# A change to a kernel

A Trainium2 kernel in raw Bass. Each change is traced through the code before it is run; then its result is given, and at the end why.

## The inputs

From the reference program:

~~~python
kernel_name = 'mk_pixart_resid_d1_seqx_r8_b65e8d'
~~~

The reference program's inputs, by name, type and shape:

~~~text
x: float32 [4, 512, 128]
ctx_1024: float32 [4, 77, 128]
condB_tau: float32 [4]
fside_BxS2_0: float32 [4, 77]
L0_xcond_Wq: float32 [128, 128]
L0_xcond_bq: float32 [128]
L0_xcond_Wk: float32 [128, 128]
L0_xcond_bk: float32 [128]
L0_xcond_Wv: float32 [128, 128]
L0_xcond_bv: float32 [128]
L0_xcond_Wo: float32 [128, 128]
L0_xcond_bo: float32 [128]
L0_ffn_expert_sel: float32 [64, 128]
L0_ffn_keys: float32 [64, 128, 128]
L0_ffn_values: float32 [64, 128, 128]
~~~

## The kernel

This version passes the check below. Parts that the changes do not touch are left out, as marked.

~~~python
from contextlib import ExitStack
import concourse.bass as bass
from concourse import mybir
F32 = mybir.dt.float32
BF16 = mybir.dt.bfloat16
F32R = mybir.dt.float32r
I32 = mybir.dt.int32
U32 = mybir.dt.uint32
ALU = mybir.AluOpType
ACT = mybir.ActivationFunctionType
AX = mybir.AxisListType
P = 128
B, L, D = 4, 512, 128
S = 77
H, E = 16, 8
HG = 4
NG = H // HG
# ... lines 18 to 23 left out
T = L // P
NT = B * T
NE, TOPK = 64, 4
GROUP = (2, 2)
FIRST = [sum(GROUP[:i]) for i in range(len(GROUP) + 1)]
TG = [T * g for g in GROUP]
# ... lines 30 to 38 stand in the diff
def block_kernel(nc, x, ctx_in, tau, fside, Wq, bq, Wk, bk, Wv, bv, Wo, bo, esel, keys, values, out, xs, ys):
    xf = x.rearrange("b l d -> (b l) d")
    of = out.rearrange("b l d -> (b l) d")
    with ExitStack() as stack:
        def sb(name, shape, dt=F32):
            return stack.enter_context(nc.sbuf_tensor(name, shape, dt))
        def sem(name):
            return stack.enter_context(nc.semaphore(name))
# ... lines 47 to 61 left out
        ident = sb("ident", [P, P])
        identb = sb("identb", [P, P], BF16)
        onesf = sb("onesf", [P, P])
        onesb = sb("onesb", [P, P], BF16)
        tri = sb("tri", [P, P], BF16)
# ... lines 67 to 72 left out
        pidx = sb("pidx", [P, 1], I32)
        pint = sb("pint", [P, 5], I32)
        pflt = sb("pflt", [P, 5])
        hrow = sb("hrow", [P, HG])
        hmask = sb("hmask", [P, HG])
        isd0 = sb("isd0", [P, 1])
# ... lines 79 to 86 stand in the diff
        st1 = sb("st1", [P, T, 6])
        mv1 = sb("mv1", [P, T, 2])
        ve1 = sb("ve1", [P, T])
        rs1 = sb("rs1", [P, T])
        xn1 = sb("xn1", [P, T, D])
        xnT = sb("xnT", [P, L])
        qf = xnT
# ... lines 94 to 108 left out
        ex = sb("ex", [P, T, NE])
        wv = sb("wv", [P, T, NE])
# ... lines 111 to 113 left out
        rgate = sb("rgate", [P, T, TOPK])
        gates = sb("gates", [P, NT * TOPK])
        OH = sb("OH", [P, max(TG), TOPK, NE], BF16)
# ... lines 117 to 129 stand in the diff
        pt1 = PT[1][:].rearrange("p v l -> p (v l)")
        o = 0
# ... lines 132 to 135 left out
        sel_nat = pt1[0:NE, o:o + D]
        o += D
        KTf = pt1[:, o:o + NG * B * S].rearrange("p (g r) -> p g r", g=NG)
        o += NG * B * S
        tau_rep, delta_bc, dl, d3 = [pt1[:, o + j * B * S:o + (j + 1) * B * S] for j in range(4)]
# ... lines 141 to 148 stand in the diff
            free += [used[:, t * TOPK * D:(t + 1) * TOPK * D] for t in range(used.shape[1] // (TOPK * D))]
        gb = [place.rearrange("p (j d) -> p j d", d=D) for place in free[0:NT]]
        room = [pt1[:, j * CH * P:(j + 1) * CH * P] for j in range(NU)]
        room += [pt0[:, j * CH * P:(j + 1) * CH * P] for j in range(NU - 2, NU)]
        xg = [room[k].rearrange("p (a d) -> p a d", a=CH) for k in range(UN)]
        xT, ke, hT, yb = room[4:6], room[6:8], room[8:10], room[10:12]
        ot = [xn1[:, k, :] for k in range(2)]
        psA = stack.enter_context(nc.psum_tensor("psA", [P, NG, 512], F32))
        psB = [stack.enter_context(nc.psum_tensor(f"psB{k}", [P, 512], F32)) for k in range(2)]
# ... lines 158 to 164 left out
        zeroed = [sem(f"zeroed{g}") for g in range(len(GROUP))]
        scattered = [sem(f"scattered{g}") for g in range(len(GROUP))]
# ... lines 167 to 171 left out
        ident_set = sem("ident_set")
        identb_set = sem("identb_set")
        tri_set = sem("tri_set")
        small_set = sem("small_set")
# ... lines 176 to 243 left out
        xn2_done = sem("xn2_done")
# ... lines 245 to 255 left out
        mask_done = sem("mask_done")
        route_ps = sem("route_ps")
        cnt_done = sem("cnt_done")
        shift_done = sem("shift_done")
# ... lines 260 to 274 stand in the diff
        g_h_sb = sem("g_h_sb")
        g_k_sb = sem("g_k_sb")
# ... lines 277 to 279 left out
        xg_in = [sem(f"xg_in{k}") for k in range(UN)]
        y_out = [sem(f"y_out{k}") for k in range(2)]
        gb_in = [sem(f"gb_in{k}") for k in range(NT)]
        o_out = [sem(f"o_out{k}") for k in range(2)]
        def at(m, d=0):
            return m[0] + (m[1] + d)
        def numbers(engine, m, chunks):
            _, vals = nc.values_load_multi_w_load_instructions(
                etab[0:1, bass.ds(at(m) * CH, chunks * CH)], engines=(engine,), min_val=0, max_val=NE - 1,
                skip_runtime_bounds_check_because="the table's values are capped where it is written")
# ... lines 290 to 300 stand in the diff
            xv = xf.rearrange("(t p) d -> p t d", p=P)
            sp.dma_start(x_sb[:, 0:T], xv[:, 0:T]).then_inc(x0_in, 16)
            sp.dma_start(w_nat[:, 1], Wk).then_inc(w_in, 16)
            sp.dma_start(ctx_nat, ctx_in.rearrange("b s d -> s b d")).then_inc(w_in, 16)
            for j, w in ((0, Wq), (2, Wv), (3, Wo)):
                sp.dma_start(w_nat[:, j], w).then_inc(w_in, 16)
            sp.dma_start(x_sb[:, T:NT], xv[:, T:NT]).then_inc(x_in, 16)
            sp.dma_start(sel_nat, esel).then_inc(late_in, 16)
            with nc.allow_non_contiguous_dma(reason="broadcast rows, small"):
                sp.dma_start(bv_bc[:], bv.rearrange("(a d) -> a d", a=1).broadcast_to([P, D])).then_inc(late_in, 16)
                sp.dma_start(bo_bc[:], bo.rearrange("(a d) -> a d", a=1).broadcast_to([P, D])).then_inc(late_in, 16)
            sp.wait_ge(zero_set, 1)
            zr = P * ZW
            half = CAP[0] * P // zr
            for j in range(half):
                sp.dma_start(xs[j * zr:(j + 1) * zr, :].rearrange("(p r) d -> p (r d)", p=P), zero[:]).then_inc(zeroed[0], 16)
            sp.dma_start(keys_sb[:], keys.rearrange("e d k -> d e k")).then_inc(k_in, 16)
            sp.dma_start(vals_sb[:], values.rearrange("e k v -> k e v")).then_inc(v_in, 16)
            for j in range(half, TILE0[-1] * P // zr):
                sp.dma_start(xs[j * zr:(j + 1) * zr, :].rearrange("(p r) d -> p (r d)", p=P), zero[:]).then_inc(zeroed[1], 16)
            sp.wait_ge(o_ps, 2 * B)
            for g in range(len(GROUP)):
                sp.wait_ge(scattered[g], 16 * TG[g] * TOPK)
                if g == 0:
                    for k in range(UN):
                        load_rows(sp, (0, k), k)
                    lo = 0
                else:
                    for k in range(UN):
                        m = TILE0[g] // CH - UN + k
                        sp.wait_ge(g_xT_ps, m + 1)
                        load_rows(sp, (0, m + UN), k)
                        store_rows(sp, (0, m), k % 2)
                    lo = TILE0[g] // CH
                hi = TILE0[g + 1] // CH - UN
                with sp.Fori(lo // UN, hi // UN) as r:
                    for k in range(UN):
                        sp.wait_ge(g_xT_ps, r * UN + (k + 1))
# ... lines 339 to 342 left out
            with sp.Fori(0, NT // 2) as r:
                t0 = r * 2
                for k in range(2):
                    sp.wait_ge(acc_done, t0 * TOPK + (k + 1) * TOPK)
                    sp.dma_start(of[bass.ds((t0 + k) * P, P), :], ot[k]).then_inc(o_out[k], 16)
            for k in range(2):
                sp.wait_ge(o_out[k], 16 * NT // 2)
        @block.gpsimd
        def _(pool):
            g = nc.gpsimd
            g.memset(onesf[:], 1.0).then_inc(ones_set, 1)
            g.memset(onev[:], 1.0).then_inc(ones_set, 1)
            g.memset(onesb[:], 1.0).then_inc(ones_set, 1)
# ... lines 356 to 362 stand in the diff
            g.memset(mhalf[:], -0.5).then_inc(small_set, 1)
            pool.wait_ge(ones_set, 3)
            g.affine_select(out=ident[:], in_=onesf[:], pattern=[[-1, P]], compare_op=ALU.is_equal, fill=0.0,
                            base=0, channel_multiplier=1).then_inc(ident_set, 1)
            g.memset(ctxT[:, :, R:RP], 0.0).then_inc(ctxT_zeroed, 1)
            g.affine_select(out=identb[:], in_=onesb[:], pattern=[[-1, P]], compare_op=ALU.is_equal, fill=0.0,
                            base=0, channel_multiplier=1).then_inc(identb_set, 1)
# ... lines 370 to 373 left out
            g.tensor_copy(selq[:, :, 0:2, :], eye.broadcast_to([P, NG, 2, HR])).then_inc(selq_set, 1)
# ... lines 375 to 378 left out
            pool.wait_ge(negm_zeroed, 1)
            g.memset(negm[:, :, 2 * HG:2 * HG + 2], 1.0).then_inc(negm_zeroed, 1)
# ... lines 381 to 387 stand in the diff
                pool.wait_ge(hmask_set, 2)
                if n >= 2:
                    pool.wait_ge(b_ps, NU * (n - 1))
                for gi in range(NG):
                    g.tensor_tensor(Ks[k][:, gi, 0:R].rearrange("p (h s) -> p h s", h=HG),
                                    K3[:, gi, n:n + 1, :].bitcast(F32).broadcast_to([P, HG, S]),
                                    hmask[:].rearrange("p h -> p h ()").broadcast_to([P, HG, S]), ALU.mult)
# ... lines 395 to 400 left out
            def rstd(n, ve, rs, eps, done):
                pool.wait_ge(eps, n + 1)
                g.tensor_tensor(rs[:], ve[:], mhalf[:], ALU.pow).then_inc(done, 1)
            def add_bo(n):
                pool.wait_ge(xn1_ready, n + 1)
                pool.wait_ge(late_in, 16 * 4)
                g.tensor_tensor(x_sb[:, n * T:(n + 1) * T, :], x_sb[:, n * T:(n + 1) * T, :],
                                bo_bc[:].rearrange("p d -> p () d").broadcast_to([P, T, D]), ALU.add
                                ).then_inc(xb_ready, 1)
            scatters = []
            def scatter(count):
                for _ in range(min(count, len(scatters))):
# ... lines 413 to 423 stand in the diff
                    pool.wait_ge(o_ps, 2 * b)
                for p in range(NG // 2):
                    for a in range(2):
                        cols = slice((2 * p + a) * HR, (2 * p + a + 1) * HR)
                        v0, tail = UP * p + 2 * a, UP * p + UP - 1
                        g.tensor_tensor(Vb[:, v0:v0 + 2, a, :].rearrange("p c (h e) -> p c h e", h=HG),
                                        vt[:, b, 0:2, cols].rearrange("p c (h e) -> p c h e", h=HG),
                                        vmask[:, 0:2, :].rearrange("p c h -> p c h ()").broadcast_to([P, 2, HG, E]),
                                        ALU.mult)
                        ins = g.tensor_tensor(Vb[:, tail:tail + 1, a, :].rearrange("p c (h e) -> p c h e", h=HG),
                                              vt[:, b, 2:3, cols].rearrange("p c (h e) -> p c h e", h=HG),
# ... lines 435 to 441 stand in the diff
            g.affine_select(out=vm1[:], in_=onev[:, 0, :], pattern=[[-S, HG]], compare_op=ALU.is_ge, fill=0.0,
                            base=P + P // 2, channel_multiplier=1).then_inc(vm1_set, 1)
            pool.wait_ge(vm0_set, 1)
            g.affine_select(out=vmask[:, 0:3], in_=vm0[:], pattern=[[-P, 3], [S, HG]], compare_op=ALU.is_ge, fill=0.0,
                            base=S - 1, channel_multiplier=-1).then_inc(vmask_set, 1)
            pool.wait_ge(vm1_set, 1)
            g.affine_select(out=vm2[:], in_=vm1[:], pattern=[[S, HG]], compare_op=ALU.is_ge, fill=0.0,
                            base=S - 1 - P - P // 2, channel_multiplier=-1).then_inc(vm2_set, 1)
            pool.wait_ge(vm2_set, 1)
            g.affine_select(out=vmask[:, 3], in_=vm2[:], pattern=[[0, HG]], compare_op=ALU.is_ge, fill=0.0,
                            base=-(P // 2), channel_multiplier=1).then_inc(vmask_set, 1)
# ... lines 453 to 470 left out
            for n in range(B + 2):
                if 2 <= n + 1 < B:
# ... lines 473 to 494 stand in the diff
        @block.scalar
        def _(act):
            a = nc.scalar
            with nc.allow_non_contiguous_dma(reason="bias columns and broadcast rows, small"):
                for r in range(3):
                    act.dma_start(bkS[r * HR:(r + 1) * HR, :], bk.rearrange("(g p) -> p g", p=HR)).then_inc(b_in, 16)
                act.dma_start(tau_bc[:], tau.rearrange("(a d) -> a d", a=1).broadcast_to([P, B])).then_inc(b_in, 16)
                act.dma_start(delta_bc.rearrange("p (b s) -> p b s", b=B),
                              fside.rearrange("(a b) s -> a b s", a=1).broadcast_to([P, B, S])).then_inc(b_in, 16)
                act.dma_start(bq_col[:], bq.rearrange("(p a) -> p a", a=1)).then_inc(late_in, 16)
            act.wait_ge(wT_ps, 1)
            a.copy(wT[:, 0], psB[0][:, 0:D]).then_inc(wT_sb, 1)
            a.copy(wT[:, 2:4].rearrange("p j d -> p (j d)"), psB[0][:, 2 * D:4 * D]).then_inc(wT_sb, 1)
            act.wait_ge(late_in, 16 * 4)
            def copy_xnT(n):
# ... lines 510 to 512 left out
                a.copy(xnT[:], psA[:, NG - 1, :]).then_inc(xnT_sb, 1)
            def copy_q(n):
# ... lines 515 to 517 left out
                a.activation(qh[:], psA[:, 2, :], ACT.Identity, bias=bq_col[:, 0:1]).then_inc(qh_sb, 1)
                a.activation(qf[:], psA[:, 2, :], ACT.Identity, bias=bq_col[:, 0:1]).then_inc(qf_sb, 1)
            def copy_stack(n, k):
                act.wait_ge(isd0_set, 2)
                for gi in range(NG):
                    act.wait_ge(stack_ps, NG * n + gi + 1)
                    a.activation(qs[k][:, gi, :], psA[:, gi, :], ACT.Identity, bias=isd0[:, 0:1]).then_inc(stack_sb, 1)
# ... lines 525 to 596 left out
            def copy_gxT(m, k):
                act.wait_ge(g_xT_ps, at(m, 1))
                a.copy(xT[k], psA[:, k, :]).then_inc(g_xT_sb, 1)
            def stage_keys(m, k, es):
                for j in range(CH):
                    ins = a.copy(ke[k][:, j * P:(j + 1) * P], keys_sb[:, bass.ds(es[j], 1), :].rearrange("p a d -> p (a d)"))
                ins.then_inc(g_k_sb, 1)
            act.wait_ge(etab_done, 1)
            act.wait_ge(k_in, 16)
            with act.Fori(0, NCH // UN) as r:
                es = numbers(mybir.EngineType.Activation, (r * UN, 0), UN)
                for u in range(UN):
                    copy_gxT((r * UN, u), u % 2)
                    stage_keys((r * UN, u), u % 2, es[u])
        @block.vector
        def _(dve):
            v = nc.vector
            v.memset(zero[:], 0.0).then_inc(zero_set, 1)
            dve.wait_ge(iota_set, 4)
            v.tensor_scalar(pint[:, 0:1], pidx[:], 3, 3, ALU.logical_shift_right, ALU.bitwise_and).then_inc(pint_set, 1)
            v.tensor_scalar(pint[:, 1:2], pidx[:], 31, None, ALU.bitwise_and).then_inc(pint_set, 1)
            v.tensor_scalar(pint[:, 2:3], pidx[:], 3, None, ALU.bitwise_and).then_inc(pint_set, 1)
            v.tensor_scalar(pint[:, 3:4], pidx[:], 1, 15, ALU.logical_shift_right, ALU.bitwise_and).then_inc(pint_set, 1)
# ... lines 620 to 622 left out
            v.tensor_scalar(isd[:], pflt[:, 3:4], float(HG), None, ALU.is_equal).then_inc(isd_set, 1)
            v.memset(isd0[0:3 * HR], 0.0).then_inc(isd0_set, 1)
            v.tensor_scalar(isd0[3 * HR:P], pflt[3 * HR:P, 3:4], float(HG), None, ALU.is_equal).then_inc(isd0_set, 1)
            v.tensor_scalar(rm[:, 0:1], pflt[:, 1:2], float(2 * HG), None, ALU.is_equal).then_inc(rm_set, 1)
            v.tensor_scalar(rm[:, 1:2], pflt[:, 1:2], float(2 * HG + 1), None, ALU.is_equal).then_inc(rm_set, 1)
# ... lines 628 to 636 left out
            def ln_aggr(n, st, mv, ve, stats, aggr, eps):
# ... lines 638 to 642 left out
                v.tensor_scalar(ve[:], mv[:, :, 1:2].rearrange("p t a -> p (t a)"), EPS, None, ALU.add).then_inc(eps, 1)
            def ln_apply(n, src, dst, mv, rs, aggr, rstd_sem, done):
# ... lines 645 to 674 left out
            def split_max(n, k):
# ... lines 676 to 681 left out
                v.scalar_tensor_tensor(out=negm[:, :, HG:2 * HG], in0=m, scalar=-1.0, in1=negm[:, :, 0:HG],
                                       op0=ALU.mult, op1=ALU.subtract).then_inc(split_lo, 1)
            def normalise(n):
# ... lines 685 to 687 left out
                v.tensor_tensor(aT[:], aT[:], rden[:], ALU.mult).then_inc(att_done, 1)
            def residual(n):
                dve.wait_ge(y_ps, n + 1)
                dve.wait_ge(xb_ready, n + 1)
                v.tensor_tensor(x1_sb[:, bass.ds(n * T, T), :], psM[:].rearrange("p (t d) -> p t d", t=T),
                                x_sb[:, bass.ds(n * T, T), :],
                                ALU.add).then_inc(x1_done, 1)
# ... lines 695 to 700 left out
            def choose(n):
                dve.wait_ge(ex_done, n + 1)
                v.tensor_scalar(wv[:], ex[:], -1.0, -1.0, ALU.mult, ALU.add).then_inc(w_done, 1)
                dve.wait_ge(w_done, n + 1)
                for t in range(T):
                    ins = v.max(top[:, t, :], wv[:, t, :])
                ins.then_inc(top_done, 1)
                dve.wait_ge(top_done, n + 1)
                for t in range(T):
                    ins = v.max_index(tidx[:, t, :], top[:, t, :], wv[:, t, :])
                ins.then_inc(idx_done, 1)
                v.reciprocal(rgate[:], top[:, :, 0:TOPK]).then_inc(rgate_done, 1)
# ... lines 713 to 723 stand in the diff
                dve.wait_ge(oh_done, n + 1)
                with nc.allow_low_precision(reason="sums of 0 and 1, at most 1: exact"):
                    v.tensor_reduce(mask[:, t0:t0 + T, :], OH[:, t0:t0 + T].rearrange("p t k e -> p t e k"), AX.X,
                                    ALU.add).then_inc(mask_done, 1)
# ... lines 728 to 777 stand in the diff
            v.tensor_copy(wkS, psB[1][:, 0:D].rearrange("p (g c) -> p g () c", g=NG).broadcast_to([P, NG, 3, HR])
                          ).then_inc(wkS_set, 1)
            dve.wait_ge(ctxT_ps, 1)
            v.tensor_copy(ctxT[:, :, 0:S], psM[:, 0:B * S].rearrange("p (b s) -> p b s", b=B)).then_inc(ctxT_sb, 1)
            v.tensor_copy(ctxT[:, :, S:R].rearrange("p b (h s) -> p b h s", h=HG - 1),
                          psM[:, 0:B * S].rearrange("p (b s) -> p b () s", b=B).broadcast_to([P, B, HG - 1, S])
                          ).then_inc(ctxT_sb, 1)
            dve.wait_ge(b_in, 16 * 5)
            v.tensor_copy(tau_rep.rearrange("p (b s) -> p b s", b=B),
                          tau_bc[:].rearrange("p b -> p b ()").broadcast_to([P, B, S])).then_inc(tau_set, 1)
            dve.wait_ge(tau_set, 1)
            for gi in range(NG):
                dve.wait_ge(kT_ps, gi + 1)
                v.scalar_tensor_tensor(out=KTf[0:3 * HR, gi, :], in0=psA[0:3 * HR, gi, 0:B * S], scalar=bkS[:, gi:gi + 1],
                                       in1=tau_rep[0:3 * HR], op0=ALU.add, op1=ALU.mult).then_inc(kTf_set, 1)
# ... lines 793 to 795 left out
            v.tensor_tensor(dl[lastb], delta_bc[lastb], dh[lastb].bitcast(F32), ALU.subtract).then_inc(dl_set, 1)
            dve.wait_ge(dl_set, 1)
            dve.wait_ge(rm_set, 3)
            v.tensor_scalar(d3[lastb], dl[lastb], rm[lastb, 1:2], rm[lastb, 2:3], ALU.mult, ALU.add).then_inc(d3_set, 1)
# ... lines 800 to 829 left out
            for n in range(B + 2):
# ... lines 831 to 847 left out
                if n + 2 < B:
                    norm1_apply(n + 2)
# ... lines 850 to 877 stand in the diff
            relu_hidden((0, NCH - 1), (NCH - 1) % 2)
            copy_out((0, NCH - 2), 0, (NCH - 2) * 8)
            copy_out((0, NCH - 1), 1, (NCH - 2) * 8)
            dve.wait_ge(gates_done, B)
            for t in range(NT):
                dve.wait_ge(gb_in[t], 16 * TOPK)
                if t >= 2:
                    dve.wait_ge(o_out[t % 2], 16 * (t // 2))
                for c in range(TOPK):
# ... lines 887 to 890 left out
                    v.scalar_tensor_tensor(out=ot[t % 2], in0=gb[t][:, c, :], scalar=gates[:, j:j + 1],
                                           in1=prev, op0=ALU.mult, op1=ALU.add).then_inc(acc_done, 1)
        @block.tensor
        def _(pe):
            t_ = nc.tensor
            pe.wait_ge(w_in, 16 * 5)
            pe.wait_ge(ident_set, 1)
            t_.transpose(psB[1][:, 0:D], w_nat[:, 1, :], ident[:]).then_inc(wkT_ps, 1)
# ... lines 899 to 989 left out
            def turn_xn2(n):
                pe.wait_ge(xn2_done, n + 1)
                pe.wait_ge(x1_done, n + 1)
                transposes(xn2_sb[:, n * T:(n + 1) * T], psM, xn2T_ps)
            def logits(n):
                pe.wait_ge(xn2T_sb, n + 1)
# ... lines 996 to 1017 stand in the diff
            pe.wait_ge(kTf_set, NG)
            turn_xn1(0)
# ... lines 1020 to 1038 left out
            for n in range(B + 2):
# ... lines 1040 to 1053 left out
                    scores(n, k, 2, 3)
                if 1 <= n <= B:
                    attend(n - 1, 1 - k, 0)
# ... lines 1057 to 1064 stand in the diff
                        scores_for_max(n + 1, 1 - k, u)
                    if 2 <= n < B and u == turn:
                        turn_xn2(n - 2)
# ... lines 1068 to 1070 left out
                        logits(n - 2)
                    if 1 <= n <= B:
                        attend(n - 1, 1 - k, 2 + u)
# ... lines 1074 to 1086 stand in the diff
                    pe.wait_ge(g_xT_sb, at(m, -1))
                for j in range(CH):
                    ins = t_.transpose(psA[:, k % 2, j * P:(j + 1) * P], xg[k][:, j, :], ident[:])
                ins.then_inc(g_xT_ps, 1)
            def times_keys(m, k):
                pe.wait_ge(g_xT_sb, at(m, 1))
                pe.wait_ge(g_k_sb, at(m, 1))
# ... lines 1094 to 1100 stand in the diff
                pe.wait_ge(g_h_sb, at(m, 1))
                if not isinstance(m[0], int) or m[1] >= 2:
                    pe.wait_ge(g_y_sb, at(m, -1))
                for j in range(CH):
                    ins = t_.matmul((psO, psM)[k][:, j * D:(j + 1) * D], hT[k][:, j * P:(j + 1) * P],
# ... lines 1106 to 1111 stand in the diff
            turn_rows((0, 1), 1, 16)
            es = numbers(mybir.EngineType.PE, (0, 0), UN)
            times_keys((0, 0), 0)
            def step(m, arrived, es_before):
                base, off = m
                turn_rows((base, off + 1), (off + 1) % UN, arrived)
                times_keys(m, off % 2)
# ... lines 1119 to 1124 stand in the diff
                    step((r * UN, u), r * 16 + 16 * ((u + 1) // UN + 1), es[u])
            es = numbers(mybir.EngineType.PE, (0, NCH - UN - 1), UN + 1)
            for m in range(NCH - UN, NCH - 1):
                step((0, m), 16 * ((m + 1) // UN + 1), es[m % UN])
            m = (0, NCH - 1)
            times_keys(m, (NCH - 1) % 2)
            times_values((0, NCH - 2), (NCH - 2) % 2, es[UN - 1])
# ... lines 1132 to 1151 left out
~~~

## The check

Each version is built for the chip and then run in the instruction-level simulator with its race detector on. The run must end, and the outputs must be finite and agree with the reference within bounds. A version can fail by a data race, a semaphore race, a deadlock, NaN or inf, wrong values, a read of memory that it has not written, or a refusal by the build. The simulator fills memory that was never written with NaN and refuses most reads of bytes that still belong to an earlier tile.

## Change 1, to the kernel above

~~~diff
--- before.py
+++ after.py
@@ -30,9 +30,13 @@
 CAP = [t * TOPK + NE for t in TG]
 TILE0 = [sum(CAP[:i]) for i in range(len(GROUP) + 1)]
 CH = 4
+TABLE = T * NE + NE
 NCH = TILE0[-1] // CH
+POOL = [i for i, g in enumerate(GROUP) for _ in range(g)]
+UNIT = [n - FIRST[i] for n, i in enumerate(POOL)]
+FULL = [TILE0[i] + ((u + 1) * T * P * TOPK - NE) // P + NE for i, u in zip(POOL, UNIT)]
 UN = 4
-EARLY = (4, 9)
+EARLY = (7, 9, 6)
 SCALE = 1.0 / float(E) ** 0.5
 EPS = 1e-5
 ZW = 4
@@ -79,8 +83,8 @@
         isd = sb("isd", [P, 1])
         rm = sb("rm", [P, 3])
         iota_e = sb("iota_e", [P, NE])
-        jcol = sb("jcol", [P, 1])
-        gbase = sb("gbase", [P, 1])
+        jcol = sb("jcol", [P, len(GROUP)])
+        gbase = sb("gbase", [P, len(GROUP)])
         zeros64 = sb("zeros64", [P, NE])
         mhalf = sb("mhalf", [P, T])
         zero = sb("zero", [P, ZW * D])
@@ -117,13 +121,23 @@
         mask = sb("mask", [P, max(TG), NE], BF16)
         cnt_i = sb("cnt_i", [P, NE], I32)
         cnt_t = sb("cnt_t", [P, NE], I32)
-        ntile = sb("ntile", [P, NE])
-        incl = sb("incl", [P, NE])
+        ntile = [sb(f"ntile{u}", [P, NE]) for u in range(max(GROUP))]
+        newt = sb("newt", [P, NE])
+        incl = [sb(f"incl{u}", [P, NE]) for u in range(max(GROUP))]
         excl = sb("excl", [P, NE])
-        sbase = sb("sbase", [P, NE])
-        slotf = sb("slotf", [P, max(TG) * TOPK])
+        sbase = [sb(f"sbase{u}", [P, NE]) for u in range(max(GROUP))]
+        thr = sb("thr", [P, NE])
+        dbase = sb("dbase", [P, NE])
+        pos = sb("pos", [P, T, NE])
+        far = sb("far", [P, T, NE])
+        slotf = sb("slotf", [P, T * TOPK])
         slots = sb("slots", [P, NT * TOPK], I32)
+        sloti = sb("sloti", [P, T * TOPK], I32)
+        srow = sb("srow", [P, T * TOPK], I32)
+        stile = sb("stile", [P, T * TOPK], I32)
         lecmp = sb("lecmp", [P, NE])
+        eju = sb("eju", [P, B])
+        ejw = sb("ejw", [P, len(GROUP)])
         ej = sb("ej", [P, len(GROUP)])
         etab = sb("etab", [1, TILE0[-1]], I32)
         pt0 = PT[0][:].rearrange("p v l -> p (v l)")
@@ -141,8 +155,8 @@
         wkS = pt1[:, o + 5 * B * S:o + 5 * B * S + NG * 3 * HR].rearrange("p (g r c) -> p g r c", g=NG, r=3)
         dh = pt1[:, o + 4 * B * S:o + 5 * B * S].bitcast(F32R)
         ctxT = pt0[:, 0:B * RP].rearrange("p (b r) -> p b r", b=B)
-        pos = pt0[:, 0:max(TG) * NE].rearrange("p (t e) -> p t e", e=NE)
-        prod = pt0[:, 1024:2048].rearrange("p (t k e) -> p t k e", k=TOPK, e=NE)
+        prod = [z.rearrange("p (t k e) -> p t k e", k=TOPK, e=NE)
+                for z in (xn1[:].rearrange("p t d -> p (t d)"), xnT[:])]
         free = [pt0[:, t * TOPK * D:(t + 1) * TOPK * D] for t in range(8)]
         for used in (vt[:].rearrange("p b c d -> p (b c d)"), OH[:].rearrange("p t k e -> p (t k e)").bitcast(F32),
                      Vb[:].rearrange("p v r c -> p (v r c)"), rden[:]):
@@ -260,15 +274,18 @@
         ntile_done = sem("ntile_done")
         incl_done = sem("incl_done")
         excl_done = sem("excl_done")
+        unit_done = sem("unit_done")
+        far_done = sem("far_done")
+        eju_done = sem("eju_done")
         base_done = sem("base_done")
         pos_done = sem("pos_done")
         prod_done = sem("prod_done")
         slotf_done = sem("slotf_done")
+        bits_done = sem("bits_done")
         slots_done = sem("slots_done")
         ej_done = sem("ej_done")
         ejT_ps = sem("ejT_ps")
         etab_done = sem("etab_done")
-        step_done = sem("step_done")
         g_xT_ps = sem("g_xT_ps")
         g_xT_sb = sem("g_xT_sb")
         g_h_ps = sem("g_h_ps")
@@ -290,11 +307,11 @@
             return [vals[c * CH:(c + 1) * CH] for c in range(chunks)]
         block = stack.enter_context(nc.Block())
         def load_rows(sp, m, k):
-            sp.dma_start(xg[k], xs[bass.ds(at(m) * (CH * P), CH * P), :].rearrange("(a p) d -> p a d", p=P)
+            sp.dma_start(xg[k], xs[bass.ds(at(m) * (CH * P), CH * P), :].rearrange("(p a) d -> p a d", p=P)
                          ).then_inc(xg_in[k], 16)
         def store_rows(sp, m, k):
             sp.wait_ge(g_y_sb, at(m, 1))
-            sp.dma_start(ys[bass.ds(at(m) * (CH * P), CH * P), :].rearrange("(a p) d -> p a d", p=P),
+            sp.dma_start(ys[bass.ds(at(m) * (CH * P), CH * P), :].rearrange("(p a) d -> p a d", p=P),
                          yb[k].rearrange("p (a d) -> p a d", a=CH)).then_inc(y_out[k], 16)
         @block.sync
         def _(sp):
@@ -356,7 +373,7 @@
             g.iota(pidx[:], pattern=[[0, 1]], base=0, channel_multiplier=1).then_inc(iota_set, 1)
             g.iota(iota_e[:], pattern=[[1, NE]], base=0, channel_multiplier=0,
                    allow_small_or_imprecise_dtypes=True).then_inc(iota_set, 1)
-            g.iota(jcol[:], pattern=[[0, 1]], base=0, channel_multiplier=1,
+            g.iota(jcol[:], pattern=[[CAP[0], len(GROUP)]], base=0, channel_multiplier=1,
                    allow_small_or_imprecise_dtypes=True).then_inc(iota_set, 1)
             g.iota(hrow[:], pattern=[[1, HG]], base=0, channel_multiplier=0,
                    allow_small_or_imprecise_dtypes=True).then_inc(iota_set, 1)
@@ -381,7 +398,8 @@
             g.affine_select(out=tri[:], in_=onesb[:], pattern=[[1, P]], compare_op=ALU.is_gt, fill=0.0,
                             base=0, channel_multiplier=-1).then_inc(tri_set, 1)
             g.memset(zeros64[:], 0.0).then_inc(small_set, 1)
-            g.memset(gbase[:], 0.0).then_inc(small_set, 1)
+            for i in range(len(GROUP)):
+                g.memset(gbase[:, i:i + 1], float(TILE0[i])).then_inc(small_set, 1)
             def spread_keys(n, k):
                 pool.wait_ge(k3_set, 2 if n else 1)
                 pool.wait_ge(delta_set, 1)
@@ -413,11 +431,11 @@
                     j = scatters.pop(0)
                     g.indirect_dma_start(out=xs[:, :], out_offset=bass.IndirectOffsetOnAxis(ap=slots[:, j:j + 1], axis=0),
                                          in_=xn2_sb[:, j // TOPK, :], in_offset=None).then_inc(scattered[j // (TG[0] * TOPK)], 16)
-            def take_slots(i):
-                pool.wait_ge(slots_done, i + 1)
-                pool.wait_ge(xn2_done, FIRST[i + 1])
-                pool.wait_ge(zeroed[i], 16 * CAP[i] // ZW)
-                scatters.extend(FIRST[i] * T * TOPK + j for j in range(TG[i] * TOPK))
+            def take_slots(n):
+                pool.wait_ge(slots_done, n + 1)
+                pool.wait_ge(xn2_done, n + 1)
+                pool.wait_ge(zeroed[POOL[n]], 16 * CAP[POOL[n]] // ZW)
+                scatters.extend(n * T * TOPK + j for j in range(T * TOPK))
             def spread_values(b):
                 pool.wait_ge(vt_sb, b + 1)
                 if b:
@@ -435,7 +453,7 @@
                                               vmask[:, 2 + a:3 + a, :].rearrange("p c h -> p c h ()"
                                                                                  ).broadcast_to([P, 1, HG, E]), ALU.mult)
                 ins.then_inc(vb_set, 1)
-            pool.wait_ge(small_set, 3)
+            pool.wait_ge(small_set, 2 + len(GROUP))
             rstd(0, ve1, rs1, ve_done, ln1_rstd)
             g.affine_select(out=vm0[:], in_=onev[:], pattern=[[P, 3], [-S, HG]], compare_op=ALU.is_ge, fill=0.0,
                             base=0, channel_multiplier=1).then_inc(vm0_set, 1)
@@ -473,22 +491,30 @@
                     spread_keys(n + 1, (n + 1) % 2)
                 if 2 <= n <= B:
                     spread_values(n - 1)
-                if n - 2 in FIRST[1:-1]:
-                    take_slots(FIRST.index(n - 2) - 1)
-                    scatter(EARLY[0])
+                if n >= B:
+                    scatter(EARLY[n - B])
                 if n >= 2:
                     rstd(n - 2, ve2, rs2, ve2_done, ln2_rstd)
-                scatter(EARLY[1] if n == B else len(scatters))
                 if n + 2 < B:
                     rstd(n + 2, ve1, rs1, ve_done, ln1_rstd)
                     add_bo(n + 2)
-            take_slots(len(GROUP) - 1)
+                if n == B - 1:
+                    take_slots(0)
+                    scatter(EARLY[2])
+                if n == B:
+                    scatter(len(scatters))
+                    take_slots(1)
             scatter(len(scatters))
+            for n in range(2, B):
+                take_slots(n)
+                scatter(len(scatters))
             for j in range(NT * TOPK):
-                grp = 0 if j < TG[0] * TOPK else 1
-                if j in (0, TG[0] * TOPK):
+                n = j // (T * TOPK)
+                grp = POOL[n]
+                if j % (T * TOPK) == 0:
+                    chunks = min(-(-FULL[n] // CH), TILE0[grp + 1] // CH)
                     for k in range(2):
-                        pool.wait_ge(y_out[k], 16 * TILE0[grp + 1] // CH // 2)
+                        pool.wait_ge(y_out[k], 16 * ((chunks + 1 - k) // 2))
                 g.indirect_dma_start(out=gb[j // TOPK][:, j % TOPK, :], out_offset=None, in_=ys[0:TILE0[grp + 1] * P, :],
                                      in_offset=bass.IndirectOffsetOnAxis(ap=slots[:, j:j + 1], axis=0)
                                      ).then_inc(gb_in[j // TOPK], 16)
@@ -713,11 +739,10 @@
                 dve.wait_ge(idx_done, n + 1)
                 v.tensor_copy(tidf[:], tidx[:]).then_inc(tidf_done, 1)
                 dve.wait_ge(tidf_done, n + 1)
-                i = 0 if n < FIRST[1] else 1
-                t0 = (n - FIRST[i]) * T
-                if i:
-                    dve.wait_ge(prod_done, FIRST[i])
-                    dve.wait_ge(route_ps, i)
+                t0 = UNIT[n] * T
+                if POOL[n]:
+                    dve.wait_ge(prod_done, 2 * (FIRST[POOL[n]] + UNIT[n] - 1))
+                    dve.wait_ge(route_ps, FIRST[POOL[n]])
                 v.tensor_tensor(OH[:, t0:t0 + T], iota_e[:].rearrange("p e -> p () () e").broadcast_to([P, T, TOPK, NE]),
                                 tidf[:, :, 0:TOPK].rearrange("p t k -> p t k ()").broadcast_to([P, T, TOPK, NE]),
                                 ALU.is_equal).then_inc(oh_done, 1)
@@ -728,50 +753,87 @@
                 dve.wait_ge(rgate_done, n + 1)
                 v.tensor_scalar(gates[:, bass.ds(n * (T * TOPK), T * TOPK)], rgate[:].rearrange("p t k -> p (t k)"),
                                 -1.0, None, ALU.mult).then_inc(gates_done, 1)
-            def route(i):
-                dve.wait_ge(route_ps, i + 1)
-                v.tensor_scalar(cnt_i[:], psA[:, 3, 0:NE], float(P - 1), None, ALU.add).then_inc(cnt_done, 1)
-                dve.wait_ge(cnt_done, i + 1)
+            def route_counts(n):
+                i, u = POOL[n], UNIT[n]
+                dve.wait_ge(route_ps, n + 1)
+                v.tensor_scalar(cnt_i[:], psA[:, n, T * NE:(T + 1) * NE], float(P - 1), None, ALU.add).then_inc(cnt_done, 1)
+                dve.wait_ge(cnt_done, n + 1)
                 v.tensor_scalar(cnt_t[:], cnt_i[:], 7, None, ALU.logical_shift_right).then_inc(shift_done, 1)
-                dve.wait_ge(shift_done, i + 1)
-                v.tensor_copy(ntile[:], cnt_t[:]).then_inc(ntile_done, 1)
-                dve.wait_ge(ntile_done, i + 1)
-                if i:
-                    dve.wait_ge(step_done, 2 * i)
-                v.tensor_tensor_scan(incl[:], ntile[:], zeros64[:], gbase[:, 0:1], ALU.add, ALU.add).then_inc(incl_done, 1)
-                dve.wait_ge(incl_done, i + 1)
+                dve.wait_ge(shift_done, n + 1)
+                v.tensor_copy(ntile[u][:], cnt_t[:]).then_inc(ntile_done, 1)
+                dve.wait_ge(ntile_done, n + 1)
+                fresh, start = ntile[0], gbase[:, i:i + 1]
+                if u:
+                    v.tensor_tensor(newt[:], ntile[u][:], ntile[u - 1][:], ALU.subtract).then_inc(unit_done, 1)
+                    v.tensor_scalar(thr[:], ntile[u - 1][:], float(P), None, ALU.mult).then_inc(unit_done, 1)
+                    dve.wait_ge(unit_done, 4 * i + 1)
+                    fresh, start = newt, incl[u - 1][:, NE - 1:NE]
+                v.tensor_tensor_scan(incl[u][:], fresh[:], zeros64[:], start, ALU.add, ALU.add).then_inc(incl_done, 1)
+                dve.wait_ge(incl_done, n + 1)
                 c = CAP[i]
-                v.tensor_scalar(lecmp[0:c, :], incl[0:c, :], jcol[0:c, 0:1], 0.0, ALU.is_le, ALU.add,
-                                accum_out=ej[0:c, i:i + 1]).then_inc(ej_done, 1)
-                v.tensor_tensor(excl[:], incl[:], ntile[:], ALU.subtract).then_inc(excl_done, 1)
-                dve.wait_ge(excl_done, i + 1)
-                v.tensor_scalar(sbase[:], excl[:], float(P), None, ALU.mult).then_inc(base_done, 1)
-                dve.wait_ge(base_done, i + 1)
-                v.tensor_tensor(pos[:, 0:TG[i], :],
-                                psA[:, 0:2, :].rearrange("p a c -> p (a c)")[:, 0:TG[i] * NE].rearrange("p (t e) -> p t e", e=NE),
-                                sbase[:].rearrange("p e -> p () e").broadcast_to([P, TG[i], NE]), ALU.add
-                                ).then_inc(pos_done, 1)
-                dve.wait_ge(pos_done, i + 1)
-                for b in range(GROUP[i]):
-                    done = FIRST[i] + b
-                    if done:
-                        dve.wait_ge(slotf_done, done)
-                    v.tensor_tensor(prod, OH[:, b * T:(b + 1) * T],
-                                    pos[:, b * T:(b + 1) * T].rearrange("p t e -> p t () e").broadcast_to([P, T, TOPK, NE]),
+                v.tensor_scalar(lecmp[0:c, :], incl[u][0:c, :], jcol[0:c, i:i + 1], 0.0, ALU.is_le, ALU.add,
+                                accum_out=eju[0:c, n:n + 1]).then_inc(eju_done, 1)
+                v.tensor_tensor(excl[:], incl[u][:], ntile[u][:], ALU.subtract).then_inc(excl_done, 1)
+                dve.wait_ge(excl_done, n + 1)
+                v.tensor_scalar(sbase[u][:], excl[:], float(P), None, ALU.mult).then_inc(base_done, 1)
+                dve.wait_ge(base_done, n + 1)
+                if u:
+                    v.tensor_tensor(dbase[:], sbase[u][:], sbase[u - 1][:], ALU.subtract).then_inc(unit_done, 1)
+                    dve.wait_ge(eju_done, n + 1)
+                    v.tensor_scalar(ejw[0:c, i:i + 1], eju[0:c, n - 1:n], float(NE), -float(NE), ALU.is_ge, ALU.mult
+                                    ).then_inc(unit_done, 1)
+                    dve.wait_ge(unit_done, 4 * i + 4)
+                    v.scalar_tensor_tensor(out=ej[0:c, i:i + 1], in0=ejw[0:c, i:i + 1], scalar=eju[0:c, n - 1:n],
+                                           in1=eju[0:c, n:n + 1], op0=ALU.add, op1=ALU.add).then_inc(ej_done, 1)
+            def route_places(n):
+                i, u = POOL[n], UNIT[n]
+                local = psA[:, n, 0:T * NE].rearrange("p (t e) -> p t e", e=NE)
+                def each(z):
+                    return z[:].rearrange("p e -> p () e").broadcast_to([P, T, NE])
+                if n:
+                    dve.wait_ge(prod_done, 2 * n)
+                if not u:
+                    v.tensor_tensor(pos[:], local, each(sbase[0]), ALU.add).then_inc(pos_done, 1)
+                else:
+                    dve.wait_ge(unit_done, 4 * i + 2)
+                    v.tensor_tensor(far[:], local, each(thr), ALU.is_ge).then_inc(far_done, 1)
+                    v.tensor_tensor(pos[:], local, each(sbase[u - 1]), ALU.add).then_inc(far_done, 1)
+                    dve.wait_ge(unit_done, 4 * i + 3)
+                    dve.wait_ge(far_done, 3 * i + 1)
+                    v.tensor_tensor(far[:], far[:], each(dbase), ALU.mult).then_inc(far_done, 1)
+                    dve.wait_ge(far_done, 3 * i + 3)
+                    v.tensor_tensor(pos[:], pos[:], far[:], ALU.add).then_inc(pos_done, 1)
+            def route_slots(n):
+                u = UNIT[n]
+                dve.wait_ge(pos_done, n + 1)
+                for h in range(2):
+                    t0 = h * T // 2
+                    if n:
+                        dve.wait_ge(slotf_done, 2 * n - 1 + h)
+                    v.tensor_tensor(prod[h], OH[:, u * T + t0:u * T + t0 + T // 2],
+                                    pos[:, t0:t0 + T // 2].rearrange("p t e -> p t () e").broadcast_to([P, T // 2, TOPK, NE]),
                                     ALU.mult).then_inc(prod_done, 1)
-                    if done == B - 1:
-                        dve.wait_ge(ejT_ps, len(GROUP))
-                        v.tensor_scalar(etab[:], psA[0:1, 2, 0:TILE0[-1]], float(NE - 1), None, ALU.min
-                                        ).then_inc(etab_done, 1)
-                    dve.wait_ge(prod_done, done + 1)
-                    v.tensor_reduce(slotf[:, b * T * TOPK:(b + 1) * T * TOPK], prod.rearrange("p t k e -> p (t k) e"),
+                for h in range(2):
+                    dve.wait_ge(prod_done, 2 * n + h + 1)
+                    v.tensor_reduce(slotf[:, h * 8:h * 8 + 8], prod[h].rearrange("p t k e -> p (t k) e"),
                                     AX.X, ALU.add).then_inc(slotf_done, 1)
-                dve.wait_ge(slotf_done, FIRST[i + 1])
-                j0, nj = FIRST[i] * T * TOPK, TG[i] * TOPK
-                v.tensor_copy(slots[:, j0:j0 + nj], slotf[:, 0:nj]).then_inc(slots_done, 1)
-                if i + 1 < len(GROUP):
-                    v.tensor_scalar(jcol[:], jcol[:], float(CAP[i]), None, ALU.add).then_inc(step_done, 1)
-                    v.tensor_scalar(gbase[:], gbase[:], float(CAP[i]), None, ALU.add).then_inc(step_done, 1)
+                j0 = n * T * TOPK
+                dve.wait_ge(slotf_done, 2 * n + 2)
+                if n:
+                    dve.wait_ge(slots_done, n)
+                v.tensor_copy(sloti[:], slotf[:]).then_inc(bits_done, 1)
+                dve.wait_ge(bits_done, 5 * n + 1)
+                v.tensor_scalar(srow[:], sloti[:], P - 1, 2, ALU.bitwise_and, ALU.logical_shift_left).then_inc(bits_done, 1)
+                v.tensor_scalar(stile[:], sloti[:], 7, CH - 1, ALU.logical_shift_right, ALU.bitwise_and).then_inc(bits_done, 1)
+                v.tensor_scalar(sloti[:], sloti[:], -CH * P, None, ALU.bitwise_and).then_inc(bits_done, 1)
+                dve.wait_ge(bits_done, 5 * n + 3)
+                v.tensor_tensor(srow[:], srow[:], stile[:], ALU.bitwise_or).then_inc(bits_done, 1)
+                dve.wait_ge(bits_done, 5 * n + 5)
+                v.tensor_tensor(slots[:, j0:j0 + T * TOPK], srow[:], sloti[:], ALU.bitwise_or).then_inc(slots_done, 1)
+            def table(i):
+                dve.wait_ge(ejT_ps, i + 1)
+                v.tensor_scalar(etab[:, TILE0[i]:TILE0[i + 1]], psA[0:1, FIRST[i + 1] - 1, TABLE:TABLE + CAP[i]],
+                                float(NE - 1), None, ALU.min).then_inc(etab_done, 1)
             norm1_stats(0)
             norm1_apply(0)
             dve.wait_ge(wkT_ps, 1)
@@ -850,28 +912,49 @@
                 if more:
                     maxima(n + 1, 1 - k, 6, 2 * T)
                     split_max(n + 1, 1 - k)
-                if n in (B - 1, B + 1):
-                    choose(n - 3)
-                    choose(n - 2)
                 if 1 <= n <= B:
                     normalise(n - 1)
-                if n - 1 in FIRST[1:-1]:
-                    route(FIRST.index(n - 1) - 1)
-            route(len(GROUP) - 1)
+                if 2 <= n <= B:
+                    choose(n - 2)
+                if n == B - 1:
+                    route_counts(0)
+                    route_places(0)
+                    route_slots(0)
+                if n == B:
+                    route_counts(1)
+                    route_places(1)
+                    route_slots(1)
+                    table(0)
+            route_counts(2)
+            route_places(2)
+            route_slots(2)
             def relu_hidden(m, k):
                 dve.wait_ge(g_h_ps, at(m, 1))
-                v.tensor_scalar(hT[k], psA[:, 2 + k, :], 0.0, None, ALU.max).then_inc(g_h_sb, 1)
+                v.tensor_scalar(hT[k], psB[k][:], 0.0, None, ALU.max).then_inc(g_h_sb, 1)
             def copy_out(m, k, stored):
                 dve.wait_ge(g_y_ps, at(m, 1))
                 if stored is not None:
                     dve.wait_ge(y_out[k], stored)
                 v.tensor_copy(yb[k], (psO, psM)[k][:]).then_inc(g_y_sb, 1)
             relu_hidden((0, 0), 0)
+            choose(3)
             relu_hidden((0, 1), 1)
             copy_out((0, 0), 0, None)
             relu_hidden((0, 2), 0)
             copy_out((0, 1), 1, None)
-            with dve.Fori(1, (NCH - 2) // 2) as r:
+            relu_hidden((0, 3), 1)
+            copy_out((0, 2), 0, 16)
+            route_counts(3)
+            relu_hidden((0, 4), 0)
+            copy_out((0, 3), 1, 16)
+            route_places(3)
+            relu_hidden((0, 5), 1)
+            copy_out((0, 4), 0, 32)
+            route_slots(3)
+            relu_hidden((0, 6), 0)
+            copy_out((0, 5), 1, 32)
+            table(1)
+            with dve.Fori(3, (NCH - 2) // 2) as r:
                 for k in range(2):
                     relu_hidden((r * 2, k + 1), (1 + k) % 2)
                     copy_out((r * 2, k), k, r * 16)
@@ -996,22 +1079,22 @@
                 for t in range(T):
                     ins = t_.matmul(psM[:, t * NE:(t + 1) * NE], xn2T[:, t * P:(t + 1) * P], selT[:], start=True, stop=True)
                 ins.then_inc(lg_ps, 1)
-            def count(i):
-                pe.wait_ge(mask_done, FIRST[i + 1])
-                for bank in range((TG[i] + 7) // 8):
-                    t0, t1 = 8 * bank, min(8 * bank + 8, TG[i])
-                    po = psA[:, bank, 0:(t1 - t0) * NE].rearrange("p (t e) -> p t e", e=NE)
-                    t_.matmul(po, tri[:], mask[:, t0:t1], start=True, stop=False)
-                    for t in range(t1 - 1):
-                        t2 = max(t + 1, t0)
-                        t_.matmul(po[:, t2 - t0:t1 - t0, :], onesb[:], mask[:, t:t + 1, :].broadcast_to([P, t1 - t2, NE]),
-                                  start=False, stop=(t == t1 - 2))
-                for t in range(TG[i]):
-                    ins = t_.matmul(psA[:, 3, 0:NE], onesb[:], mask[:, t, :], start=(t == 0), stop=(t == TG[i] - 1))
+            def count(n):
+                i, u = POOL[n], UNIT[n]
+                pe.wait_ge(mask_done, n + 1)
+                po = psA[:, n, 0:T * NE].rearrange("p (t e) -> p t e", e=NE)
+                t_.matmul(po, tri[:], mask[:, u * T:(u + 1) * T], start=True, stop=False)
+                for t in range((u + 1) * T - 1):
+                    t2 = max(t + 1, u * T)
+                    t_.matmul(po[:, t2 - u * T:T, :], onesb[:], mask[:, t:t + 1, :].broadcast_to([P, (u + 1) * T - t2, NE]),
+                              start=False, stop=(t == (u + 1) * T - 2))
+                for t in range((u + 1) * T):
+                    ins = t_.matmul(psA[:, n, T * NE:(T + 1) * NE], onesb[:], mask[:, t, :], start=(t == 0),
+                                    stop=(t == (u + 1) * T - 1))
                 ins.then_inc(route_ps, 1)
             def turn_table(i):
                 pe.wait_ge(ej_done, i + 1)
-                t_.matmul(psA[0:1, 2, TILE0[i]:TILE0[i + 1]], ej[0:CAP[i], i:i + 1], ident[0:CAP[i], 0:CAP[i]],
+                t_.matmul(psA[0:1, FIRST[i + 1] - 1, TABLE:TABLE + CAP[i]], ej[0:CAP[i], i:i + 1], ident[0:CAP[i], 0:CAP[i]],
                           start=True, stop=True).then_inc(ejT_ps, 1)
             pe.wait_ge(late_in, 16 * 4)
             t_.transpose(psO[:, 0:NE], sel_nat, ident[0:NE, 0:NE]).then_inc(selT_ps, 1)
@@ -1057,8 +1140,14 @@
                     attend(n - 1, 1 - k, 1)
                 if more:
                     stack_q(n + 1, 1 - k)
+                if n == B - 1:
+                    count(0)
+                if n == B:
+                    count(1)
                 if n >= 2:
                     project_out(n - 2)
+                if n == B + 1:
+                    count(2)
                 turn, lg = (4, 6) if n == B - 1 else (5, 7)
                 for u in range(2 * T):
                     if more:
@@ -1074,13 +1163,8 @@
                 if n >= B:
                     turn_xn2(n - 2)
                     logits(n - 2)
-                if n - 1 in FIRST[1:]:
-                    i = FIRST.index(n - 1) - 1
-                    if i:
-                        pe.wait_ge(pos_done, i)
-                    count(i)
-            for i in range(len(GROUP)):
-                turn_table(i)
+                if n == B:
+                    turn_table(0)
             def turn_rows(m, k, arrived):
                 pe.wait_ge(xg_in[k], arrived)
                 if not isinstance(m[0], int) or m[1] >= 2:
@@ -1094,7 +1178,7 @@
                 if not isinstance(m[0], int) or m[1] >= 2:
                     pe.wait_ge(g_h_sb, at(m, -1))
                 for j in range(CH):
-                    ins = t_.matmul(psA[:, 2 + k, j * P:(j + 1) * P], ke[k][:, j * P:(j + 1) * P],
+                    ins = t_.matmul(psB[k][:, j * P:(j + 1) * P], ke[k][:, j * P:(j + 1) * P],
                                     xT[k][:, j * P:(j + 1) * P], start=True, stop=True)
                 ins.then_inc(g_h_ps, 1)
             def times_values(m, k, es):
@@ -1106,6 +1190,7 @@
                                     vals_sb[:, bass.ds(es[j], 1), :].rearrange("p a d -> p (a d)"), start=True, stop=True)
                 ins.then_inc(g_y_ps, 1)
             pe.wait_ge(etab_done, 1)
+            pe.wait_ge(slots_done, 2)
             pe.wait_ge(k_in, 16)
             pe.wait_ge(v_in, 16)
             turn_rows((0, 0), 0, 16)
@@ -1119,6 +1204,9 @@
                 times_values((base, off - 1), (off - 1) % 2, es_before)
             for m in range(1, UN):
                 step((0, m), 16 * ((m + 1) // UN + 1), es[m - 1])
+                if m == 1:
+                    count(3)
+            turn_table(1)
             with pe.Fori(1, NCH // UN - 1) as r:
                 es = numbers(mybir.EngineType.PE, (r * UN, -1), UN + 1)
                 for u in range(UN):
~~~

### Trace

1. Hunks in order.
- Constants: TABLE, POOL, UNIT, FULL, EARLY. jcol and gbase become one column per group. ntile, incl and sbase become per unit; newt, thr, dbase, far, pos, sloti, srow, stile, eju and ejw are new.
- prod moves from pt0 to xn1 and xnT.
- Semaphores unit_done, far_done, eju_done and bits_done are added and step_done goes.
- The row order inside a chunk becomes "(p a)".
- Pool: take_slots goes per batch, scatters are respread, gathers wait for fewer stores.
- DVE: route is split into route_counts, route_places, route_slots and table, partly inside the expert pipeline.
- PE: count(n) writes psA bank n, turn_table writes bank FIRST[i+1]-1, hidden products move to psB, and a slots_done wait is added.

2. Numbers. T=4, TG=[8,8], CAP=[96,96], TILE0=[0,96,192], NCH=48, TABLE=320, POOL=[0,0,1,1], UNIT=[0,1,0,1], FULL=[79,95,175,191]. Bank n holds ranks in columns 0:256 and counts in 256:320. The table takes 320:416 of bank 1 (i=0) or bank 3 (i=1). All fit in 512 columns.

3. Does count(n) accumulate correctly? `po` starts with tri, then adds t=0..6 for u=1 with t2=max(t+1,4), so each later tile gets all earlier tiles. The count group's start=True clears the bank's written-bits, but `po` has finished its sums by then. The table's start=True comes later still. Values hold.

4. Are the places right? For u=1, newt=ntile1-ntile0 and the scan starts from incl0's last column. A rank at or above thr=128*ntile0 uses sbase1, a lower one sbase0, by the dbase product. Table: where eju0=64, ejw=-64 and ej=eju1; otherwise ejw=0 and eju1=0, because incl1 starts at unit 0's total. Correct. Slot permutation: (s&127)<<2 | (s>>7)&3 | s&-512 is row p*4+a of its chunk, which is the "(p a)" view. Load and store changed alike.

5. Semaphore counts. unit_done per group: newt 1, thr 2, dbase 3, ejw 4; the waits 4i+1, +2, +3, +4 match DVE's order. far_done rises 3 per u=1 unit; waits 3i+1 and 3i+3 match. bits_done rises 1+3+1=5 per n; waits 5n+1, 5n+3 and 5n+5 match. prod_done and slotf_done rise 2 per n. small_set is awaited at 2+2: zeros64, mhalf and two gbase memsets give 4.

6. Reuse of OH and mask. choose(2) waits prod_done 2 and route_ps 2; choose(3) waits prod_done 4. Unit 0's products are 2 and unit 1's bring 4, so OH is free. count(1), the last reader of mask's first half, gives route_ps 2. It stands earlier in PE's n=4 than logits(2), so choose(2) is not stuck.

7. Does the early count hang? PE n=3 count(0) waits mask_done 1, from choose(0) in DVE's n=2. count(1) at n=4 needs choose(1) from n=3. count(2) at n=5 needs choose(2) from n=4, which needs logits(2) at the end of PE's n=4. turn_table(0) follows logits(2) and waits ej_done 1, from route_counts(1) after choose(2). count(3) follows step (0,1); choose(3) follows relu_hidden (0,0), which needs only times_keys (0,0). No cycle shows. Pool's take_slots(1) comes after rstd(2), so xn2 is not held back.

8. Pipeline waits. copy_out 2..5 use 16,16,32,32, and the loop starts at r=3 with 48: three earlier stores on that buffer. Relus 0..6 and copies 0..5 precede r=3, which does relu 7 and copy 6. Counts agree.

9. psM: times_values for chunk 1 writes it after g_h_sb 2. That relu follows choose(3) on DVE, which waits ex_done 4, so the logits have been consumed. prod in xn1 and xnT: route_slots(0) follows route_ps 1, issued after PE's first three n=3 scores. The last transposes and stack_q(3) precede it on PE. Some uses are in left-out lines, but the order seen suffices.

10. Gathers: unit 0 waits for ceil(79/4)=20 chunks, 10 stores per buffer. Indices reach at most tile 78. The declared source ys[0:96*128] also covers chunks 20..23, still being stored. The passing scatters likewise declare all of xs beside unordered zeroing of group 1, so actual addresses appear to count; this is a lesser doubt.

11. Bank sharing of turn_table(1). It writes bank 3 after ej_done 2, while route_places(3) must read bank 3, columns 0:256. Does anything separate them? Between route_counts(3) and route_places(3), DVE does relu_hidden (0,4), waiting g_h_ps 5. PE gives that in the Fori, after turn_table(1), and matmuls complete in program order. So the table matmul has finished before route_places(3) reads. Closed.

12. The same question for turn_table(0). PE at n=4: `pe.wait_ge(ej_done, i + 1)`, then a matmul into `psA[0:1, 1, 320:416]`. DVE at n=4: route_counts(1) ends with the instruction that increments ej_done, and route_places(1) comes straight after. It waits prod_done 2, unit_done 2 and 3, and far_done 1 and 3, all DVE's own. It reads `local = psA[:, 1, 0:256]` twice, once for far and once for pos. No wait on ejT_ps stands before these reads; that wait is in table(0), after route_slots(1). PE does not wait pos_done either: the old `pe.wait_ge(pos_done, i)` was removed, and the old table had bank 2, apart from the places.

13. So ej_done releases PE's write to bank 1, quadrant 0, just as DVE begins reading the same bank and quadrant. Columns are disjoint, but the Trainium skill's PSUM page states that a TensorE write and a VectorE read of one bank and 32-partition quadrant collide even at disjoint columns, and that nothing arbitrates. PE normally sits at that wait, since logits(2) already fed choose(2). The two 256-column reads outlast a semaphore hop, so overlap is likely on the ordinary schedule.

14. Remaining: times_keys on psB frees banks 2 and 3 for counts 2 and 3. turn_rows overwrites banks 0 and 1 only after etab_done 1 and slots_done 2, so those reads are finished. The arithmetic would give right values if the collision had no effect.

15. Forecast: the first fault met is the unordered pair in bank 1, turn_table(0) against route_places(1). A gather range beside later stores ranks behind it. The remaining doubt is whether the detector compares banks or only bytes, since the byte ranges do not overlap. A data race by PSUM bank conflict is expected.

Verdict before the run: it fails with a data race (chance of passing: 32 in 100).

### Result

The version failed with a data race.

~~~text
PsumBankConflict: PSUM bank conflict (core 0): PE WRITE(psA) and the earlier DVE READ(psA) both use PSUM bank 1, partitions 0-31, and nothing orders them: the earlier instruction is DVE instruction #256 and engine PE is only synchronized with DVE instructions through #254.
Prior Instruction I-1749 : DVE TensorTensor out=[dt.float32@pos_set:[[256, 128], [1, 256]]] in=[dt.float32@psA_set+512:[[2048, 128], [1, 256]], dt.float32@sbase0_set:[[64, 128], [0, 4], [1, 64]]] op=AluOpType.add  update:S[far_done]++1
Current Instruction I-2593 :  PE Matmult wait:S[ej_done]>=1 out=[dt.float32@psA_set+832:[[2048, 1], [1, 96]]] in=[dt.float32@ident_set:[[128, 96], [1, 96]], dt.float32@ej_set:[[2, 96], [1, 1]]] start_tensor_calc=True stop_tensor_calc=True tile_size=(128, 32) tile_position=(0, 0)  update:S[ejT_ps]++1
~~~

## Trying a fix

Steps 12 and 13 found it: I-2593, `turn_table(0)`, released by `ej_done` at 1, writes bank 1 while I-1749, `route_places(1)`'s `far_done` add, DVE #256, reads it; PE knows DVE only through #254. PE needs `pos_done` 2 before the table matmul; step 11 already orders `turn_table(1)`.

~~~diff
--- before.py
+++ after.py
@@ -1165,4 +1165,5 @@
                     logits(n - 2)
                 if n == B:
+                    pe.wait_ge(pos_done, FIRST[1])
                     turn_table(0)
             def turn_rows(m, k, arrived):
~~~

The final add of `route_places(1)` waits for `far_done` 3, so `pos_done` 2 comes after both bank 1 reads. No cycle forms, since DVE waits for `ejT_ps` only later, in `table(0)`. The third increment follows `route_slots(1)`'s own wait for 2. The remaining risk is a fault hidden behind this one, chiefly a gather whose declared source covers chunks still being stored, or a clash in left-out lines. Chance of passing: 77 in 100.

The patched version passed the check.

The run confirms that `pos_done` 2 orders both bank reads before `turn_table(0)` and that no wait hangs; it was not run on a chip. The patch cures the fault. It gives up the table matmul's overlap with `route_places(1)`, including the `far` product and last add, which read SBUF alone. The feared gather range raised no complaint, though its declared source still covers chunks 20 to 23; `ys[0:TILE0[grp + 1] * P, :]` could be narrowed to the awaited chunks.

## Why change 1 failed

The rule is in the message and on the Trainium skill's PSUM page: conflicts go by bank and quadrant, so disjoint columns do not help. Before the change the table went to bank 2, while the places read bank 0 alone (`TG[i] * NE` is 512 columns).

A run on the chip could be harmed too: the PSUM page says that a TensorE write overlapping a VectorE read raises `PSUM_COLLISION` and mostly corrupts the read. Whether they overlap on a given run depends on timing.

The trace in hindsight. Steps 12 and 13 decided it. Step 11's contrast holds: four hidden products precede `turn_table(1)`, so `g_h_ps` 5 comes after it, and the patched version passed with that table's order untouched. Step 15's doubt over banks or bytes is settled: the checker compares banks. Step 10's doubt is settled for this check: 20 chunks are awaited and 24 declared for the first gather, and the patched version passed with that gap; its reason, that actual addresses "appear to count", remains an inference. Steps 7 and 9 rest partly on left-out lines. Step 13's claim of likely overlap is an estimate, though an unordered pair is enough for the checker.

To carry over. When a matmul output moves into a PSUM bank and quadrant that another engine also reads or writes, check that each such access is ordered with the matmul: either the matmul waits for a count raised after that access, not merely for its operand, or the access waits for the matmul, as in step 11. When such a wait is added, check that the awaited reads do not stand behind that engine's later work.
